# A change to a kernel

A Trainium2 kernel in raw Bass. Each change is traced through the code before it is run; then its result is given, and at the end why.

## The inputs

From the reference program:

~~~python
kernel_name = 'mk_seq_preln_d1_jaxref_r4_5e5b03'
~~~

The reference program's inputs, by name, type and shape:

~~~text
L0_attn_hidden_states: float32 [2, 2048, 256]
L0_attn_Wq: float32 [256, 256]
L0_attn_bq: float32 [256]
L0_attn_Wk: float32 [256, 256]
L0_attn_bk: float32 [256]
L0_attn_Wv: float32 [256, 256]
L0_attn_bv: float32 [256]
L0_attn_Wo: float32 [768, 256]
L0_attn_bo: float32 [256]
L0_attn_Wg: float32 [256, 3]
L0_attn_bg: float32 [3]
L0_attn_Wc: float32 [1024, 256]
L0_attn_bc: float32 [256]
L0_attn_Ws: float32 [256, 1]
L0_attn_bs: float32 [1]
L0_ffn_ln1_w: float32 [256]
L0_ffn_ln2_w: float32 [256]
L0_ffn_wqkv: float32 [384, 256]
L0_ffn_wo: float32 [256, 256]
L0_ffn_gate_w: float32 [8, 256]
L0_ffn_w13: float32 [8, 1024, 256]
L0_ffn_w2: float32 [8, 256, 512]
~~~

## The kernel

This version passes the check below. Parts that the changes do not touch are left out, as marked.

~~~python
from contextlib import ExitStack
import concourse.bass as bass
import numpy as np
from concourse import mybir
F32 = mybir.dt.float32
BF16 = mybir.dt.bfloat16
I32 = mybir.dt.int32
U32 = mybir.dt.uint32
ALU = mybir.AluOpType
ACT = mybir.ActivationFunctionType
AX = mybir.AxisListType
P = 128
B, L, H = 2, 2048, 256
C = H // P
T = B * L // P
TB = L // P
# ... lines 17 to 21 left out
SCALE = 0.25
NH, NKV, HD = 16, 4, 16
GRP = NH // NKV
QKVW = (NH + 2 * NKV) * HD
E = 8
FFN = 512
NEG = -1e30
class Names(dict):
    def __getattr__(self, name):
        return self[name]
class Chain:
    def __init__(self, eng, sem, base=0):
        self.eng, self.sem, self.base, self.k = eng, sem, base, 0
# ... lines 35 to 47 left out
def build(nc, x, Wq, bq, Wk, bk, Wv, bv, Wo, bo, Wg, bg, Wc, bc, Ws, bs,
          ln1_w, ln2_w, wqkv, wo, gate_w, w13, w2, cos_t, sin_t, out):
    with ExitStack() as whole:
        def sb(name, shape, dt=F32, ctx=whole):
            return ctx.enter_context(nc.sbuf_tensor(name, shape, dt))
        def ps(name, shape, dt=F32, ctx=whole):
            return ctx.enter_context(nc.psum_tensor(name, shape, dt))
        stage_sems = []
        def sem(name):
            stage_sems.append(nc.alloc_semaphore(name=name))
            return stage_sems[-1]
# ... lines 59 to 63 left out
        ident = sb("ident", [P, P])
        ones = sb("ones", [P, P])
        x1 = sb("x1", [P, T, H])
        halfpow = sb("halfpow", [P, 1])
        x_rows = x.rearrange("b (t p) h -> p (b t) h", p=P)
        with ExitStack() as layer1:
# ... lines 70 to 82 left out
            GS = sb1("GS", [P, T, 4])
# ... lines 84 to 90 left out
    x_rows, x1, base, xnT, ident, ones, GS = v.x_rows, v.x1, v.base, v.xnT, v.ident, v.ones, v.GS
    G = 4
    with ExitStack() as ctx:
        stats = sb("stats", [P, 2, G, 6], F32, ctx)
        mv = sb("mv", [P, 2, G, 2], F32, ctx)
# ... lines 96 to 98 left out
        pT = ps("pT", [P, 2, 2, C, P], F32, ctx)
        pG = ps("pG", [P, 512], F32, ctx)
        x_in = [sem(f"x_in{k}") for k in range(G)]
        w_in, small_in, const0, const1 = sem("w_in"), sem("small_in"), sem("const0"), sem("const1")
# ... lines 103 to 108 left out
            def _(sp):
                def load(i, k):
                    sp.dma_start(x1[:, i * G + k, :], x_rows[:, i * G + k, :]).then_inc(x_in[k], 16)
                for k in range(G):
                    load(0, k)
                with sp.Fori(1, T // G) as i:
                    for k in range(G):
                        sp.wait_ge(x_in[k], 16 * i)
                        load(i, k)
# ... lines 118 to 209 left out
    base, xnT, ident, ones, GS = v.base, v.xnT, v.ident, v.ones, v.GS
# ... lines 211 to 232 left out
                def _(sp):
                    sp.wait_ge(s32_out, 1)
                    for b in range(B):
                        sp.dma_start(srow[b:b + 1, :].rearrange("a (t n) -> a t n", n=P),
                                     S32[b * TB:(b + 1) * TB, :]).then_inc(srow_in, 16)
                    sp.wait_ge(srow_in, 16 * B)
# ... lines 239 to 345 left out
            prob = sb("prob", [P, 2, 512], F32, c3)
# ... lines 347 to 364 left out
                def _(pool):
                    nc.gpsimd.iota(iota_i[:, :], pattern=[[1, P]], base=0, channel_multiplier=0).then_inc(iota_in, 1)
                    pool.wait_ge(iota_in, 1)
                    nc.gpsimd.tensor_copy(iota_f[:, :], iota_i[:, :]).then_inc(iota_done, 1)
                    pool.wait_ge(sel_mm, B)
                    for t in list(range(0, TB * B, CT)):
                        last = nc.gpsimd.tensor_tensor(base[:, t:t + CT, :], base[:, t:t + CT, :],
                                                       v.bo_b[:, :].unsqueeze(1).to_broadcast([P, CT, H]), ALU.add)
                        last.then_inc(bo_in, 1)
# ... lines 374 to 522 left out
def stage4(nc, layer, sb, ps, sem, env):
    v = Names(env)
    base, xnT, ident, GS, x1 = v.base, v.xnT, v.ident, v.GS, v.x1
    HALF = WIN // 2
    TOK = TB * WIN + HALF
    CW = TOK // 3
# ... lines 529 to 535 left out
    with ExitStack() as ctx:
# ... lines 537 to 546 left out
        stats = sb("stats4", [P, 2, 6], F32, ctx)
        mv = sb("mv4", [P, 2, 2], F32, ctx)
# ... lines 549 to 551 left out
        pS = ps("pS4", [P, 2, 512], F32, ctx)
        pPT = ps("pPT4", [P, 512], F32, ctx)
        pO = ps("pO4", [P, 2, 512], F32, ctx)
# ... lines 555 to 558 left out
        with nc.Block() as block:
            @block.gpsimd
            def _(pool):
                nc.gpsimd.memset(block_p[:, :, :], 0.0).then_inc(s.zero4, 1)
                for t in range(T):
                    k = t % 2
                    pool.wait_ge(s.z_mv, t + 1)
                    nc.gpsimd.tensor_scalar(rstd[:, k, 0:1], mv[:, k, 1:2], 0.25, 1e-6, ALU.mult, ALU.add).then_inc(s.pow_in, 1)
                    pool.wait_ge(s.pow_in, t + 1)
                    if t >= 2:
                        pool.wait_ge(s.x1_out, t - 1)
                    nc.gpsimd.tensor_tensor(rstd[:, k, 1:2], rstd[:, k, 0:1], v.halfpow[:, :], ALU.pow).then_inc(s.z_rstd, 1)
# ... lines 571 to 644 left out
            def _(act):
                def projected(n):
                    b, g, w, m = pieces[n]
                    act.wait_ge(s.qk_mm, n + 1)
                    dst = (kT if w else qT)[:, m, b, g * CW:(g + 1) * CW]
                    if w:
                        nc.scalar.activation(dst, pQK[:, n % 2, 0:CW], ACT.Identity, bias=v.bqk[:, 1, m:m + 1]).then_inc(s.qk_out, 1)
                    else:
                        nc.scalar.activation(dst, pQK[:, n % 2, 0:CW], ACT.Identity, bias=bqs[:, m:m + 1],
                                             scale=SCALE).then_inc(s.qk_out, 1)
# ... lines 655 to 683 left out
            def _(dve):
# ... lines 685 to 718 left out
                def norm(t):
# ... lines 720 to 724 left out
                    nc.vector.scalar_tensor_tensor(out=x1[:, t, :], in0=z[:, k, :], scalar=rstd[:, k, 1:2],
                                                   in1=x1[:, t, :], op0=ALU.mult, op1=ALU.add).then_inc(s.x1_out, 1)
                nc.vector.tensor_scalar(bqs[:, :], v.bqk[:, 0, :], SCALE, None, ALU.mult).then_inc(s.bq_in, 1)
                dve.wait_ge(s.wvT_mm, 1)
                nc.vector.tensor_copy(wvT[:, :, :].rearrange("p m h -> p (m h)"), pO[:, 0, :]).then_inc(s.wvT_out, 1)
                dve.wait_ge(s.wvo_mm, 1)
                nc.vector.tensor_copy(wvo[:, :, :].rearrange("p c h -> p (c h)"), pO[:, 1, :]).then_inc(s.wvo_out, 1)
# ... lines 732 to 745 left out
def stages_layer2(nc, whole, sb, ps, sem, env):
    v = Names(env)
    with ExitStack() as late:
        ln2_b = sb("ln2_b", [P, H], F32, late)
        woT = sb("woT", [P, C, H], F32, late)
        gwT = sb("gwT", [P, C, E], F32, late)
        pad_at = sb("pad_at", [P, E], I32, late)
        mv5 = sb("mv5", [P, T, 2], F32, late)
        jrow_i = sb("jrow_i", [P, NTAB], I32, late)
        jrow, ej, before, rowf = (sb(n, [P, NTAB], F32, late) for n in ("jrow", "ej", "before", "rowf"))
        steps = sb("steps", [P, T], F32, late)
        padf, ntile, ends = (sb(n, [P, E], F32, late) for n in ("padf", "ntile", "ends"))
        counts = sb("counts", [P, E], F32, late)
        tile_expert, tile_in = (sb(n, [P, NTAB], I32, late) for n in ("tile_expert", "tile_in"))
        queue = nc.dram_tensor("queue", [E * CAP + P, REC], F32).ap()
# ... lines 761 to 767 stand in the diff
            w2T = sb("w2T", [P, FFN // P, E * H], F32, att)
            stage7(nc, sb, ps, sem, locals(), v)
# ... lines 770 to 942 stand in the diff
ROWS = NPART * HD
CH = L // 512
# ... lines 945 to 948 left out
NG = B * NKV
KSTEPS = [(c, kt) for c in range(CH) for kt in key_order(c)]
STEPS = [(gi, c, kt) for gi in range(NG) for c, kt in KSTEPS]
# ... lines 952 to 957 stand in the diff
    items = []
    for gi in range(NG):
        for c in range(CH):
# ... lines 961 to 965 left out
        at = items.index(("M", k))
# ... lines 967 to 972 left out
def schedule():
    items = background()
    done, total = [], 0
    for item in items:
        total += cost(item)
        done.append(total)
    ends, now = [], 0
    for gi, c, kt in STEPS:
# ... lines 981 to 988 stand in the diff
        while hull and hull[-1][0] == x:
            hull.pop()
# ... lines 991 to 997 stand in the diff
        if x >= hull[-1][0]:
            level = total
# ... lines 1000 to 1004 left out
        at = upto
    assert at == len(items)
    return before, beside
def contexts(s):
    if s >= 1 and STEPS[s - 1][2] == 0 and s > 1:
        return [CH * STEPS[s - 2][0] + STEPS[s - 2][1]]
    return []
class Plan:
# ... lines 1013 to 1018 stand in the diff
        self.bank, self.clear, self.count = {}, {}, {}
        counts = {"copied": 0, "mrow_out": 0, "unit_max": 0, "o_put": 0}
        last = [None] * BANKS
        for n, item in enumerate(order):
            by = {"K": "copied", "Q": "copied", "M": "mrow_out", "U": "unit_max", "O": "o_put"}[item[0]]
# ... lines 1024 to 1027 left out
        for k in range(CH * NG):
            self.units_through[k] = max(self.count[x] for x in order if x[0] == "U" and CH * x[1] + x[3] // 4 == k)
        self.last_unit = {x: CH * x[1] + x[3] // 4 for x in order
# ... lines 1031 to 1039 stand in the diff
        mask_row = sb("mask_row", [P, 512], F32, ctx)
        junk = sb("junk6", [P, 2, 512], BF16, ctx)
        mask_kq = sb("mask_kq", [P, P], BF16, ctx)
        Qt = sb("Qt", [P, TB, GRP, ROWS], BF16, ctx)
        Kt = sb("Kt", [P, TB, ROWS], BF16, ctx)
        rem = sb("rem", [P, 2, TB, GRP * HD], F32, ctx)
        KT = sb("KT", [P, 2, L], BF16, ctx)
        QT = sb("QT", [P, 2, GRP, L], BF16, ctx)
        VV = sb("VV", [P, 2, TB, 32], F32, ctx)
        prob = sb("prob6", [P, 3, GRP, 512], F32, ctx)
        mx = sb("mx", [P, GRP, TB, CH], F32, ctx)
        mneg = sb("mneg", [P, 2, 4, GRP], F32, ctx)
        mrem = sb("mrem", [P, 2, 4, GRP], F32, ctx)
        mpart = sb("mpart", [P, TB, GRP, 3], BF16, ctx)
# ... lines 1054 to 1068 stand in the diff
                now = src if part == 0 else rests[part - 1]
                ch.link(ns.tensor_copy(parts(at[0]), now), apart=True)
                for n in at[1:]:
                    ns.tensor_copy(parts(n), parts(at[0])).then_inc(copied, 1)
                if part < 2:
                    ch.link(ns.tensor_tensor(rests[part], now, parts(at[0]), ALU.subtract), apart=True)
        def split_queries(ns, ch, copied, t0, g, room):
            q = QKV[:, t0:t0 + TB, g * GRP * HD:(g + 1) * GRP * HD].rearrange("p t (h d) -> p t h d", d=HD)
            split(ns, ch, copied, q, lambda n: Qt[:, :, :, n * HD:(n + 1) * HD], PARTS_Q,
                  [r.rearrange("p t (h d) -> p t h d", d=HD) for r in room])
# ... lines 1079 to 1084 stand in the diff
                    sp.wait_ge(s.mrow_out, k + 1)
                    if k >= 2:
                        sp.wait_ge(mrow_in[k % 2], 64 * (k // 2))
                    for h in range(GRP):
                        sp.dma_start(QT[ROWS:ROWS + 3, par, h, cols], mrow[3 * h:3 * h + 3, cols]).then_inc(mrow_in[k % 2], 16)
                for n in range(2):
                    sp.wait_ge(mrow_in[n], 32 * CH * NG)
            @block.gpsimd
            def _(pool):
                nc.gpsimd.memset(mask_row[:, :], 0.0).then_inc(s.zero, 1)
                nc.gpsimd.memset(VV[:, :, :, :], 0.0).then_inc(s.zero, 1)
                nc.gpsimd.tensor_copy(identb[:, :], ident[:, :]).then_inc(s.masks_b, 1)
# ... lines 1097 to 1099 left out
                nc.gpsimd.memset(VV[:, :, :, HD:HD + 1], 1.0).then_inc(s.vv_init, 1)
                nc.gpsimd.memset(maskf[:, :], 0.0).then_inc(s.zero, 1)
                pool.wait_ge(s.zero, 3)
                nc.gpsimd.affine_select(out=maskf[:, :], in_=maskf[:, :], compare_op=ALU.is_ge, fill=NEG, base=0,
# ... lines 1104 to 1111 stand in the diff
                    if gi >= 1:
# ... lines 1113 to 1120 stand in the diff
                def values_in(gi):
                    t0, g = gi // NKV * TB, gi % NKV
# ... lines 1123 to 1125 left out
                    nc.gpsimd.tensor_copy(VV[:, gi % 2, :, 0:HD], QKV[:, t0:t0 + TB, at:at + HD]).then_inc(s.vparts, 1)
                def maxima_parts(k):
                    tiles = slice(4 * (k % CH), 4 * (k % CH) + 4)
                    pool.wait_ge(s.nmax, k + 1)
                    if k >= CH:
                        pool.wait_ge(s.m_mm, k - CH + 1)
# ... lines 1132 to 1134 left out
                    mch.link(nc.gpsimd.tensor_copy(mpart[:, tiles, :, 1], mrem[:, 0]))
                    mch.link(nc.gpsimd.tensor_tensor(mrem[:, 1], mrem[:, 0], mpart[:, tiles, :, 1], ALU.subtract))
# ... lines 1137 to 1153 stand in the diff
                        pe.wait_ge(s[name], count)
                    return plan.bank[item]
                def beside(item):
                    kind = item[0]
                    bank = take(item)
                    if kind == "M":
                        k = item[1]
                        pe.wait_ge(s.mparts, k + 1)
                        for j in range(4):
                            src = mpart[:, 4 * (k % CH) + j, :, :].rearrange("p h a -> p (h a)")
# ... lines 1164 to 1167 left out
                    if kind in "KQ":
                        f = item[-1]
                        if kind == "K" or gi == 0:
                            pe.wait_ge(s.qchain, 10 * gi + 5)
                            pe.wait_ge(s.kparts, 6 * gi + 3)
                        if kind == "Q":
                            pe.wait_ge(s.qchain, 10 * gi + 10)
                            pe.wait_ge(s.kparts, 6 * gi + 6)
                        for j in range(8):
                            t = 8 * f + j
                            src = Kt[:, t, :] if kind == "K" else Qt[:, t, item[2], :]
# ... lines 1179 to 1183 left out
                    if part == 0 and qt % 8 == 0:
                        pe.wait_ge(s.copied, plan.count[("Q", gi, h, qt // 8)])
# ... lines 1186 to 1189 left out
                def pair(n, pr, between):
# ... lines 1191 to 1194 left out
                    if kt == 0 and pr == 0:
                        pe.wait_ge(mrow_in[c % 2], 64 * ((CH * gi + c) // 2) + 64)
                    for hh in range(2):
                        h = 2 * pr + hh
                        p = GRP * n + h
                        if p >= NSC:
                            pe.wait_ge(s.head_exp, p - NSC + 1)
# ... lines 1202 to 1210 left out
                def values(n):
                    gi, c, kt = STEPS[n]
                    lo = max(0, kt - 4 * c) * P
                    pe.wait_ge(s.head_exp, GRP * n + GRP)
                    if kt == 0:
                        if n:
                            pe.wait_ge(s.o_out, CH * gi + c)
# ... lines 1218 to 1223 left out
                def chunk_out(k):
                    pe.wait_ge(s.o_out, k + 1)
                    bank = take(("O", k))
# ... lines 1227 to 1234 stand in the diff
                for n in range(len(STEPS)):
                    extra = plan.beside[n]
# ... lines 1237 to 1253 left out
                        chunk_out(k)
                values(last_step)
# ... lines 1256 to 1262 stand in the diff
                        par = item[1] % 2
                        act.wait_ge(s.turn_mm, plan.count[item])
                        cols = slice(item[-1] * 1024, item[-1] * 1024 + 1024)
                        dst = KT[0:ROWS, par, cols] if item[0] == "K" else QT[0:ROWS, par, item[2], cols]
                        nc.scalar.copy(dst, pMb[bank][0:ROWS, :]).then_inc(s.copied, 1)
                    if item[0] == "M":
                        k = item[1]
                        act.wait_ge(s.m_mm, k + 1)
                        if k >= CH:
# ... lines 1272 to 1279 stand in the diff
                    p = GRP * n + h
                    if n >= 3 and h == 0:
                        act.wait_ge(s.pv, n - 2)
                    act.wait_ge(s.head_mm, p + 1)
                    nc.scalar.activation(prob[:, n % 3, h, lo:512], pS[:, p % NSC, lo:512], ACT.Exp,
                                         scale=SCALE).then_inc(s.head_exp, 1)
                for h in range(GRP):
                    exponential(0, h)
                for n in range(len(STEPS)):
                    extra = plan.beside[n]
                    for place, head in enumerate((0, 1, None, 2, 3)):
                        for x in extra[place * len(extra) // 5:(place + 1) * len(extra) // 5]:
                            beside(x)
                        if n + 1 < len(STEPS) and head is not None:
# ... lines 1294 to 1305 stand in the diff
                dve.sem_inc(s.kparts, 3)
                def beside(item):
# ... lines 1308 to 1310 left out
                    dve.wait_ge(s.unit_mm, plan.count[item])
                    w = unit_width(qt, part)
                    if part == qt // 4:
                        if plan.count[item] <= 2:
                            dve.wait_ge(s.masks, 1)
                        else:
                            dve.wait_ge(s.unit_max, plan.count[item] - 2)
# ... lines 1318 to 1323 left out
                    if item in plan.last_unit:
                        k = plan.last_unit[item]
                        c = k % CH
                        dve.wait_ge(s.unit_max, plan.count[item])
# ... lines 1328 to 1332 left out
                def chunk(k, n):
# ... lines 1334 to 1336 left out
                    nc.vector.tensor_copy(oS[:, :], pO[:, :]).then_inc(s.o_out, 1)
# ... lines 1338 to 1363 left out
NTAB = MAXT + 2
def stage7(nc, sb, ps, sem, env, base_env):
    v, u = Names(env), base_env
    x1, ident, ones, QKV = u.x1, u.ident, u.ones, v.QKV
    w13T, w2T = v.w13T, v.w2T
    G = 4
    NQ = T // G
    LATE = NQ + 3
    R = 4
    RP = 3
# ... lines 1374 to 1376 left out
    with ExitStack() as ctx:
        mv = v.mv5
# ... lines 1379 to 1387 left out
        raw = sb("raw8", [P, R, 512], F32, ctx)
# ... lines 1389 to 1402 left out
        both = sb("both7", [P, 2, G, E], F32, ctx)
# ... lines 1404 to 1410 left out
        pW = ps("pW8", [P, RP, 512], F32, ctx)
# ... lines 1412 to 1418 left out
        raw_in = [sem(f"r_raw_in{k}") for k in range(R)]
# ... lines 1420 to 1424 left out
        with nc.Block() as block:
# ... lines 1426 to 1449 left out
            def _(pool):
                def root1(q):
                    four = slice(G * q, G * q + G)
# ... lines 1453 to 1456 left out
                def root2(q):
                    four = slice(G * q, G * q + G)
# ... lines 1459 to 1464 left out
                def residual(q):
                    pool.wait_ge(s.x2, G * q + G)
                    pool.wait_ge(s.xl, G * q + G)
                    four = slice(G * q, G * q + G)
# ... lines 1469 to 1508 left out
            def _(pe):
# ... lines 1510 to 1516 left out
                def project(i):
                    pe.wait_ge(s.aT_out, i + 1)
                    if i >= 2:
                        pe.wait_ge(s.x2, 2 * i - 2)
                    for j in range(2):
                        for c in range(C):
                            last = nc.tensor.matmul(pX[:, 2 * (i % 2) + j, :], aT[:, i % 2, j, c, :], v.woT[:, c, :],
                                                    start=(c == 0), stop=(c == C - 1))
                        last.then_inc(s.proj, 1)
# ... lines 1526 to 1595 left out
            def _(act):
# ... lines 1597 to 1607 left out
                def normal(q):
# ... lines 1609 to 1612 left out
                    for t in range(G * q, G * q + G):
                        nc.scalar.activation(xl[:, t % G, :], x1[:, t, :], ACT.Identity, bias=mv[:, t, 0:1],
                                             scale=rstd[:, 1, t:t + 1]).then_inc(s.xl, 1)
# ... lines 1616 to 1790 left out
def stage8(nc, sb, ps, sem, env, base_env):
    v, u = Names(env), base_env
    ident = u.ident
    with ExitStack() as ctx:
        w13T, w2T = v.w13T, v.w2T
        with ExitStack() as c2:
            FC = FFN // P
            R = 4
# ... lines 1799 to 1830 left out
                def _(sp):
                    def load(j, k):
                        row = sp.value_load(v.tile_in[0:1, bass.ds(j, 1)], min_val=0, max_val=E * CAP)
                        sp.dma_start(xq[:, k, :], v.queue[bass.ds(row, P), :]).then_inc(xq_in[k], 16)
                    for k in range(R):
                        load(k, k)
                    with sp.Fori(0, MAXT // R - 1) as i:
                        for k in range(R):
                            wait_apart(sp, s.x_T, R * i + k + 1)
                            wait_apart(sp, s.tail_in, R * i + k + 1)
                            load(R * i + k + R, k)
# ... lines 1842 to 1866 left out
                    def turn(j, k, i):
                        pe.wait_ge(xq_in[k], 16 * i + 16)
                        pe.wait_ge(s.x_out, j + 1)
                        for c in range(C):
                            last = nc.tensor.transpose(pX[:, c, :], xq[:, k, c * P:(c + 1) * P], ident[:, :])
                        last.then_inc(s.x_T, 1)
# ... lines 1873 to 1969 left out
        def _(sp):
            out_rows = u.out.rearrange("b l h -> (b l h)").rearrange("(a n) -> a n", a=P)
            acc_rows = v.acc[0:B * L, :].rearrange("l h -> (l h)").rearrange("(a n) -> a n", a=P)
            sp.dma_start(out_rows, acc_rows).then_inc(put, 16)
            sp.wait_ge(put, 16)
# ... lines 1975 to 1980 left out
def kernel(**inputs):
# ... lines 1982 to 1988 left out
    for name, a in arrays.items():
        args.append(nc.dram_tensor(name, a.shape, mybir.dt.from_np(a.dtype), kind="ExternalInput").ap())
    args.append(nc.dram_tensor("out_0_dram", (B, L, H), F32, kind="ExternalOutput").ap())
# ... lines 1992 to 1994 left out
~~~

## The check

Each version is built for the chip and then run in the instruction-level simulator with its race detector on. The run must end, and the outputs must be finite and agree with the reference within bounds. A version can fail by a data race, a semaphore race, a deadlock, NaN or inf, wrong values, a read of memory that it has not written, or a refusal by the build. The simulator fills memory that was never written with NaN and refuses most reads of bytes that still belong to an earlier tile.

## Change 1, to the kernel above

~~~diff
--- before.py
+++ after.py
@@ -761,7 +761,6 @@
         acc = nc.dram_tensor("acc", [B * L + P, H], F32).ap()
         with ExitStack() as att:
             QKV = sb("QKV", [P, T, QKVW], F32, att)
-            stage5(nc, sb, ps, sem, locals(), v)
             stage6(nc, sb, ps, sem, locals(), v)
             v.free_semaphores()
             w13T = sb("w13T", [P, C, E * 2 * FFN], F32, att)
@@ -770,173 +769,6 @@
             v.free_semaphores()
             stage8(nc, sb, ps, sem, locals(), v)
         stage9(nc, sb, ps, sem, locals(), v)
-def stage5(nc, sb, ps, sem, env, base_env):
-    v, u = Names(env), base_env
-    x1, ident, QKV = u.x1, u.ident, v.QKV
-    G = 4
-    NQ = T // G
-    NP = T // 2
-    QK = (NH + NKV) * HD
-    with ExitStack() as ctx:
-        ln1_b = sb("ln1_b", [P, H], F32, ctx)
-        wqkvT = sb("wqkvT", [P, C, QKVW], F32, ctx)
-        raw = sb("raw5", [P, 6, H], F32, ctx)
-        scaled = sb("scaled5", [P, 3, H], F32, ctx)
-        wsum = sb("wsum5", [P, 2, 3], F32, ctx)
-        cosb = sb("cosb", [P, TB, HD // 2], F32, ctx)
-        sinb = sb("sinb", [P, TB, HD // 2], F32, ctx)
-        stats = sb("stats5", [P, T, 6], F32, ctx)
-        mv = v.mv5
-        vare = sb("vare5", [P, T], F32, ctx)
-        rms = sb("rms5", [P, T], F32, ctx)
-        xT = sb("xT5", [P, 2, 2, C, P], F32, ctx)
-        byc = sb("byc5", [P, 2, 2, QK], F32, ctx)
-        bys = sb("bys5", [P, 2, 2, QK], F32, ctx)
-        pT = ps("pT5", [P, 2, 2, C, P], F32, ctx)
-        pQ = ps("pQ5", [P, 4, 512], F32, ctx)
-        pW = ps("pW5", [P, 2, 512], F32, ctx)
-        names = ("raw_in", "small_in", "ln_in", "w_times", "w_mean", "w_ready", "wT_mm", "wT_out", "stats", "mv", "vare",
-                 "rms", "xT_mm", "xT_out", "qkv_mm", "qkv_out")
-        s = Names({n: sem("q_" + n) for n in names})
-        turned, by_cos, by_sin = ([sem(f"q_{n}{k}") for k in range(2)] for n in ("turned", "by_cos", "by_sin"))
-        def rotate(eng, ns, side, n):
-            t = 2 * n + side
-            k = n % 2
-            pos = t % TB
-            eng.wait_ge(s.qkv_out, t + 1)
-            if n >= 2:
-                eng.wait_ge(turned[side], n - 1)
-            src = QKV[:, t, 0:QK].rearrange("p (n d) -> p n d", d=8)
-            for done, dst, table in ((by_cos, byc, cosb), (by_sin, bys, sinb)):
-                ns.tensor_tensor(dst[:, side, k, :].rearrange("p (n d) -> p n d", d=8), src,
-                                 table[:, pos, :].unsqueeze(1).to_broadcast([P, QK // 8, 8]),
-                                 ALU.mult).then_inc(done[side], 1)
-            eng.wait_ge(by_cos[side], n + 1)
-            eng.wait_ge(by_sin[side], n + 1)
-            o = QKV[:, t, 0:QK].rearrange("p (n a d) -> p n a d", a=2, d=8)
-            yc, ys = (y[:, side, k, :].rearrange("p (n a d) -> p n a d", a=2, d=8) for y in (byc, bys))
-            ns.tensor_tensor(o[:, :, 0, :], yc[:, :, 0, :], ys[:, :, 1, :], ALU.subtract)
-            ns.tensor_tensor(o[:, :, 1, :], yc[:, :, 1, :], ys[:, :, 0, :], ALU.add).then_inc(turned[side], 1)
-        with nc.Block() as block:
-            @block.sync
-            def _(sp):
-                sp.dma_start(ln1_b[:, :], u.ln1_w.partition_broadcast(P)).then_inc(s.ln_in, 16)
-                sp.dma_start(raw[:, 0:3, :], u.wqkv.rearrange("(t p) h -> p t h", p=P)).then_inc(s.raw_in, 16)
-                sp.dma_start(raw[:, 3:5, :], u.wo.rearrange("(t p) h -> p t h", p=P)).then_inc(s.raw_in, 16)
-                sp.dma_start(raw[0:E, 5, :], u.gate_w).then_inc(s.raw_in, 16)
-                sp.dma_start(v.ln2_b[:, :], u.ln2_w.partition_broadcast(P)).then_inc(s.small_in, 16)
-                sp.dma_start(cosb[:, :, :], u.cos_t.rearrange("(t p) n -> p t n", p=P)).then_inc(s.small_in, 16)
-                sp.dma_start(sinb[:, :, :], u.sin_t.rearrange("(t p) n -> p t n", p=P)).then_inc(s.small_in, 16)
-            @block.tensor
-            def _(pe):
-                def turn(i):
-                    if i >= 2:
-                        pe.wait_ge(s.xT_out, i - 1)
-                    for j in range(2):
-                        for c in range(C):
-                            last = nc.tensor.transpose(pT[:, i % 2, j, c, :], x1[:, 2 * i + j, c * P:(c + 1) * P],
-                                                       ident[:, :])
-                    last.then_inc(s.xT_mm, 1)
-                def project(i):
-                    pe.wait_ge(s.xT_out, i + 1)
-                    for j in range(2):
-                        t = 2 * i + j
-                        if t >= 4:
-                            pe.wait_ge(s.qkv_out, t - 3)
-                        for c in range(C):
-                            last = nc.tensor.matmul(pQ[:, t % 4, 0:QKVW], xT[:, i % 2, j, c, :], wqkvT[:, c, :],
-                                                    start=(c == 0), stop=(c == C - 1))
-                        last.then_inc(s.qkv_mm, 1)
-                turn(0)
-                turn(1)
-                pe.wait_ge(s.raw_in, 48)
-                for n in range(6):
-                    rows = E if n == 5 else P
-                    if n < 3:
-                        pe.wait_ge(s.w_ready, n + 1)
-                    src = scaled[:, n, :] if n < 3 else raw[0:rows, n, :]
-                    for c in range(C):
-                        k = 2 * n + c
-                        if k >= 2:
-                            pe.wait_ge(s.wT_out, k - 1)
-                        nc.tensor.transpose(pW[:, k % 2, 0:rows], src[:, c * P:(c + 1) * P],
-                                            ident[0:rows, 0:rows]).then_inc(s.wT_mm, 1)
-                pe.wait_ge(s.wT_out, 12)
-                for i in range(NP):
-                    project(i)
-                    if i + 2 < NP:
-                        turn(i + 2)
-            @block.scalar
-            def _(act):
-                def turned_out(i):
-                    act.wait_ge(s.xT_mm, i + 1)
-                    if i >= 2:
-                        act.wait_ge(s.qkv_mm, 2 * i - 2)
-                    nc.scalar.copy(xT[:, i % 2], pT[:, i % 2]).then_inc(s.xT_out, 1)
-                def projected(t):
-                    act.wait_ge(s.rms, t // G + 1)
-                    act.wait_ge(s.qkv_mm, t + 1)
-                    nc.scalar.activation(QKV[:, t, :], pQ[:, t % 4, 0:QKVW], ACT.Copy,
-                                         scale=rms[:, t:t + 1]).then_inc(s.qkv_out, 1)
-                turned_out(0)
-                turned_out(1)
-                for i in range(NP):
-                    projected(2 * i)
-                    projected(2 * i + 1)
-                    if i + 2 < NP:
-                        turned_out(i + 2)
-            @block.gpsimd
-            def _(pool):
-                def root(q):
-                    four = slice(G * q, G * q + G)
-                    pool.wait_ge(s.mv, G * q + G)
-                    nc.gpsimd.tensor_scalar(vare[:, four], mv[:, four, 1], 1.0 + 1e-5, 1e-10, ALU.mult,
-                                            ALU.add).then_inc(s.vare, 1)
-                    pool.wait_ge(s.vare, q + 1)
-                    nc.gpsimd.tensor_tensor(rms[:, four], vare[:, four], u.halfpow[:, :].to_broadcast([P, G]),
-                                            ALU.pow).then_inc(s.rms, 1)
-                root(0)
-                root(1)
-                pool.wait_ge(s.small_in, 48)
-                for n in range(NP):
-                    rotate(pool, nc.gpsimd, 1, n)
-                    if n % 2 == 0 and n // 2 + 2 < NQ:
-                        root(n // 2 + 2)
-            @block.vector
-            def _(dve):
-                def moments(q):
-                    for t in range(G * q, G * q + G):
-                        nc.vector.bn_stats(stats[:, t, :], x1[:, t, :]).then_inc(s.stats, 1)
-                    for t in range(G * q, G * q + G):
-                        dve.wait_ge(s.stats, t + 1)
-                        nc.vector.bn_aggr(mv[:, t, :], stats[:, t, :]).then_inc(s.mv, 1)
-                moments(0)
-                dve.wait_ge(s.ln_in, 16)
-                dve.wait_ge(s.raw_in, 48)
-                for n in range(3):
-                    nc.vector.tensor_tensor_reduce(scaled[:, n, :], raw[:, n, :], ln1_b[:, :], 1.0, 0.0, ALU.mult, ALU.add,
-                                                   wsum[:, 0, n:n + 1]).then_inc(s.w_times, 1)
-                dve.wait_ge(s.w_times, 3)
-                nc.vector.tensor_scalar(wsum[:, 1, :], wsum[:, 0, :], 1.0 / H, None, ALU.mult).then_inc(s.w_mean, 1)
-                dve.wait_ge(s.w_mean, 1)
-                for n in range(3):
-                    nc.vector.tensor_scalar(scaled[:, n, :], scaled[:, n, :], wsum[:, 1, n:n + 1], None,
-                                            ALU.subtract).then_inc(s.w_ready, 1)
-                k = 0
-                for n in range(6):
-                    for c in range(C):
-                        dve.wait_ge(s.wT_mm, k + 1)
-                        rows = E if n == 5 else P
-                        dst = (wqkvT[:, c, n * P:(n + 1) * P] if n < 3 else v.woT[:, c, (n - 3) * P:(n - 2) * P]
-                               if n < 5 else v.gwT[:, c, :])
-                        nc.vector.tensor_copy(dst, pW[:, k % 2, 0:rows]).then_inc(s.wT_out, 1)
-                        k += 1
-                moments(1)
-                dve.wait_ge(s.small_in, 48)
-                for n in range(NP):
-                    rotate(dve, nc.vector, 0, n)
-                    if n % 2 == 0 and n // 2 + 2 < NQ:
-                        moments(n // 2 + 2)
 PARTS_Q = (0, 0, 1, 1, 0, 2)
 PARTS_K = (0, 1, 0, 1, 2, 0)
 NPART = len(PARTS_Q)
@@ -952,6 +784,7 @@
 BANKS = 4
 NSC = 3
 LEAD = 4
+NP = T // 2
 def first_step(k):
     return len(KSTEPS) * (k // CH) + KSTEPS.index((k % CH, 0))
 def background():
@@ -981,8 +814,8 @@
         now += 512 - max(0, kt - 4 * c) * P + 64
         ends.append(now)
     through = [done[items.index(("M", k))] for k in range(CH * NG)]
-    points = [(0.0, through[0])]
-    for k in range(1, CH * NG):
+    points = [(0.0, through[1])]
+    for k in range(2, CH * NG):
         points.append((float(ends[max(0, first_step(k) - LEAD)]), through[k]))
     hull = []
     for x, y in points:
@@ -991,7 +824,7 @@
         while len(hull) >= 2 and (hull[-1][1] - hull[-2][1]) * (x - hull[-2][0]) <= (y - hull[-2][1]) * (hull[-1][0] - hull[-2][0]):
             hull.pop()
         hull.append((x, y))
-    before = [x for x, d in zip(items, done) if d <= through[0]]
+    before = [x for x, d in zip(items, done) if d <= through[1]]
     beside, at = [], len(before)
     for x in ends:
         upto = at
@@ -1013,6 +846,14 @@
     def __init__(self):
         self.before, self.beside = schedule()
         order = list(self.before)
+        units = self.before[1 + GRP:]
+        self.front = [("P", i) for i in range(NP // 2, NP // 2 + 3)] + self.before[:1 + GRP]
+        late = [("P", i) for i in range(NP // 2 + 3, NP)]
+        for n, item in enumerate(units):
+            if late and n % (len(units) // (NP // 2 - 2)) == 0:
+                self.front.append(late.pop(0))
+            self.front.append(item)
+        assert not late
         for s in range(len(STEPS)):
             order += self.beside[s] + [("O", k) for k in contexts(s)]
         order.append(("O", CH * NG - 1))
@@ -1031,9 +872,12 @@
                           if x[0] == "U" and self.count[x] == self.units_through[CH * x[1] + x[3] // 4]}
 def stage6(nc, sb, ps, sem, env, base_env):
     v, u = Names(env), base_env
-    QKV, ident = v.QKV, u.ident
+    x1, QKV, ident, mv = u.x1, v.QKV, u.ident, v.mv5
     plan = Plan()
     NS_ = len(KSTEPS)
+    G = 4
+    NQ = T // G
+    QK = (NH + NKV) * HD
     with ExitStack() as ctx:
         identb = sb("identb", [P, P], BF16, ctx)
         maskf = sb("maskf", [P, P], F32, ctx)
@@ -1054,15 +898,47 @@
         mrow = sb("mrow", [GRP * 3, L], BF16, ctx)
         oS = sb("oS", [P, 512], F32, ctx)
         den = sb("den", [P, 4, GRP], F32, ctx)
+        wqkvT = sb("wqkvT", [P, C, QKVW], F32, ctx)
+        cosb = sb("cosb", [P, TB, HD // 2], F32, ctx)
+        sinb = sb("sinb", [P, TB, HD // 2], F32, ctx)
+        stats = sb("stats5", [P, T, 6], F32, ctx)
+        vare = sb("vare5", [P, T], F32, ctx)
+        rms = sb("rms5", [P, T], F32, ctx)
+        wsum = sb("wsum5", [P, 2, 3], F32, ctx)
+        byc_pool = sb("byc_pool", [P, QK], F32, ctx)
+        bys_pool = sb("bys_pool", [P, QK], F32, ctx)
+        room = prob[:, :, :, :].rearrange("p r a n -> p (r a n)")
+        xT = room[:, 0:1024].rearrange("p (i j c n) -> p i j c n", i=2, j=2, c=C)
+        byc_dve, bys_dve = room[:, 1024:1024 + QK], room[:, 1024 + QK:1024 + 2 * QK]
+        scaled = room[:, 2048:2048 + 3 * H].rearrange("p (n h) -> p n h", n=3)
+        raw = room[:, 3072:3072 + 6 * H].rearrange("p (n h) -> p n h", n=6)
+        ln1_b = room[:, 4608:4608 + H]
         pS = ps("pS6", [P, NSC, 512], F32, ctx)
         pO = ps("pO6", [P, 512], F32, ctx)
         pM = ps("pM6", [P, BANKS, 512], F32, ctx)
         pMb = [pM[:, k, :].bitcast(BF16) for k in range(BANKS)]
+        pT = pO[:, :].rearrange("p (j c n) -> p j c n", j=2, c=C)
         names = ("zero", "masks", "masks_b", "kparts", "vparts", "turn_mm", "copied", "unit_mm", "unit_max", "nmax",
                  "mparts", "m_mm", "mrow_out", "head_mm", "head_exp", "pv", "o_out", "o_mm", "den_out", "o_put",
                  "vv_init", "ones_in", "qchain", "mchain", "first_chain", "first_copied")
         s = Names({n: sem("c_" + n) for n in names})
+        fnames = ("raw_in", "small_in", "ln_in", "w_times", "w_mean", "w_ready", "wT_mm", "wT_out", "stats", "mv", "vare",
+                  "rms", "xT_mm", "xT_out", "qkv_mm", "qkv_out", "turned_dve", "turned_pool", "by_dve", "by_pool")
+        f = Names({n: sem("q_" + n) for n in fnames})
         mrow_in = [sem(f"c_mrow_in{n}") for n in range(2)]
+        def rotate(eng, ns, t, nth, byc, bys, by, turned):
+            eng.wait_ge(f.qkv_out, t + 1)
+            if nth:
+                eng.wait_ge(turned, nth)
+            src = QKV[:, t, 0:QK].rearrange("p (n d) -> p n d", d=8)
+            for dst, table in ((byc, cosb), (bys, sinb)):
+                ns.tensor_tensor(dst.rearrange("p (n d) -> p n d", d=8), src,
+                                 table[:, t % TB, :].unsqueeze(1).to_broadcast([P, QK // 8, 8]), ALU.mult).then_inc(by, 1)
+            eng.wait_ge(by, 2 * nth + 2)
+            o = QKV[:, t, 0:QK].rearrange("p (n a d) -> p n a d", a=2, d=8)
+            yc, ys = (y.rearrange("p (n a d) -> p n a d", a=2, d=8) for y in (byc, bys))
+            ns.tensor_tensor(o[:, :, 0, :], yc[:, :, 0, :], ys[:, :, 1, :], ALU.subtract)
+            ns.tensor_tensor(o[:, :, 1, :], yc[:, :, 1, :], ys[:, :, 0, :], ALU.add).then_inc(turned, 1)
         def split(ns, ch, copied, src, parts, slots, rests):
             for part in range(3):
                 at = [n for n in range(NPART) if slots[n] == part]
@@ -1079,6 +955,13 @@
         with nc.Block() as block:
             @block.sync
             def _(sp):
+                sp.dma_start(ln1_b, u.ln1_w.partition_broadcast(P)).then_inc(f.ln_in, 16)
+                sp.dma_start(raw[:, 0:3, :], u.wqkv.rearrange("(t p) h -> p t h", p=P)).then_inc(f.raw_in, 16)
+                sp.dma_start(raw[:, 3:5, :], u.wo.rearrange("(t p) h -> p t h", p=P)).then_inc(f.raw_in, 16)
+                sp.dma_start(raw[0:E, 5, :], u.gate_w).then_inc(f.raw_in, 16)
+                sp.dma_start(v.ln2_b[:, :], u.ln2_w.partition_broadcast(P)).then_inc(f.small_in, 16)
+                sp.dma_start(cosb[:, :, :], u.cos_t.rearrange("(t p) n -> p t n", p=P)).then_inc(f.small_in, 16)
+                sp.dma_start(sinb[:, :, :], u.sin_t.rearrange("(t p) n -> p t n", p=P)).then_inc(f.small_in, 16)
                 sp.wait_ge(s.ones_in, 1)
                 for k in range(CH * NG):
                     par, cols = (k // CH) % 2, slice(512 * (k % CH), 512 * (k % CH) + 512)
@@ -1104,8 +987,33 @@
                                         pattern=[[1, P]], channel_multiplier=-1).then_inc(s.masks, 1)
                 pool.wait_ge(s.masks, 2)
                 nc.gpsimd.tensor_copy(mask_kq[:, :], maskf[:, :]).then_inc(s.masks_b, 1)
+                pool.wait_ge(s.masks_b, 2)
+                nc.gpsimd.memset(KT[ROWS:ROWS + 3, :, :], 1.0).then_inc(s.ones_in, 1)
                 pool.wait_ge(s.vv_init, 1)
+                pool.wait_ge(s.ones_in, 1)
                 ch = Chain(pool, s.qchain)
+                def root(q):
+                    four = slice(G * q, G * q + G)
+                    pool.wait_ge(f.mv, G * q + G)
+                    nc.gpsimd.tensor_scalar(vare[:, four], mv[:, four, 1], 1.0 + 1e-5, 1e-10, ALU.mult,
+                                            ALU.add).then_inc(f.vare, 1)
+                    pool.wait_ge(f.vare, q + 1)
+                    nc.gpsimd.tensor_tensor(rms[:, four], vare[:, four], u.halfpow[:, :].to_broadcast([P, G]),
+                                            ALU.pow).then_inc(f.rms, 1)
+                def turn(t):
+                    nth = t // 2 if t < TB else t - TB // 2
+                    rotate(pool, nc.gpsimd, t, nth, byc_pool[:, :], bys_pool[:, :], f.by_pool, f.turned_pool)
+                root(0)
+                root(1)
+                pool.wait_ge(f.small_in, 48)
+                for n in range(TB // 2):
+                    turn(2 * n + 1)
+                    if n % 2 == 0:
+                        root(n // 2 + 2)
+                root(6)
+                root(7)
+                pool.wait_ge(f.turned_dve, TB // 2)
+                pool.wait_ge(f.turned_pool, TB // 2)
                 mch = Chain(pool, s.mchain)
                 def prepare(gi):
                     t0, g = gi // NKV * TB, gi % NKV
@@ -1113,8 +1021,9 @@
                         pool.wait_ge(s.turn_mm, 10 * gi)
                     ch.at(10 * gi)
                     k = QKV[:, t0:t0 + TB, NH * HD + g * HD:NH * HD + (g + 1) * HD]
-                    split(nc.gpsimd, ch, s.kparts, k, lambda n: Kt[:, :, n * HD:(n + 1) * HD], PARTS_K,
-                          [rem[:, r, :, 0:HD] for r in range(2)])
+                    rests = [rem[:, r, :, 0:HD] if gi else oS[:, r * TB * HD:(r + 1) * TB * HD].rearrange(
+                        "p (t d) -> p t d", d=HD) for r in range(2)]
+                    split(nc.gpsimd, ch, s.kparts, k, lambda n: Kt[:, :, n * HD:(n + 1) * HD], PARTS_K, rests)
                     if gi >= 1:
                         split_queries(nc.gpsimd, ch, s.kparts, t0, g, [rem[:, r] for r in range(2)])
                         assert ch.k == 10
@@ -1137,17 +1046,47 @@
                     nc.gpsimd.tensor_copy(mpart[:, tiles, :, 2], mrem[:, 1]).then_inc(s.mparts, 1)
                 prepare(0)
                 values_in(0)
+                later = list(range(TB, T))
                 for k in range(CH * NG):
                     maxima_parts(k)
                     gi = k // CH + 1
                     if k % CH == 1 and gi < NG:
+                        if gi == NKV:
+                            pool.wait_ge(f.turned_pool, TB // 2 + TB)
+                        if gi == 1:
+                            pool.wait_ge(s.first_copied, 3)
+                            pool.wait_ge(s.first_chain, 5)
                         prepare(gi)
                     if k % CH == 3 and gi < NG:
                         values_in(gi)
+                    if k >= 1:
+                        for t in later[:2]:
+                            turn(t)
+                        del later[:2]
+                assert not later
             @block.tensor
             def _(pe):
-                pe.wait_ge(s.masks_b, 2)
-                pe.wait_ge(s.ones_in, 1)
+                def turn(i):
+                    if i:
+                        pe.wait_ge(f.xT_out, i)
+                    for j in range(2):
+                        for c in range(C):
+                            last = nc.tensor.transpose(pT[:, j, c, :], x1[:, 2 * i + j, c * P:(c + 1) * P], ident[:, :])
+                    last.then_inc(f.xT_mm, 1)
+                def project(i):
+                    pe.wait_ge(f.xT_out, i + 1)
+                    for j in range(2):
+                        t = 2 * i + j
+                        if t >= NSC:
+                            pe.wait_ge(f.qkv_out, t - NSC + 1)
+                        for c in range(C):
+                            last = nc.tensor.matmul(pS[:, t % NSC, 0:QKVW], xT[:, i % 2, j, c, :], wqkvT[:, c, :],
+                                                    start=(c == 0), stop=(c == C - 1))
+                        last.then_inc(f.qkv_mm, 1)
+                def projected_pair(i):
+                    if i + 1 < NP:
+                        turn(i + 1)
+                    project(i)
                 def take(item):
                     if plan.clear[item] is not None:
                         name, count = plan.clear[item]
@@ -1227,8 +1166,31 @@
                     for j in range(4):
                         last = nc.tensor.transpose(pM[:, bank, j * P:(j + 1) * P], oS[:, j * P:(j + 1) * P], ident[:, :])
                     last.then_inc(s.o_mm, 1)
-                for item in plan.before:
-                    beside(item)
+                turn(0)
+                pe.wait_ge(f.raw_in, 48)
+                for n in range(6):
+                    rows = E if n == 5 else P
+                    if n < 3:
+                        pe.wait_ge(f.w_ready, n + 1)
+                    src = scaled[:, n, :] if n < 3 else raw[0:rows, n, :]
+                    for c in range(C):
+                        k = 2 * n + c
+                        if k >= 2:
+                            pe.wait_ge(f.wT_out, k - 1)
+                        nc.tensor.transpose(pM[:, k % 2, 0:rows], src[:, c * P:(c + 1) * P],
+                                            ident[0:rows, 0:rows]).then_inc(f.wT_mm, 1)
+                pe.wait_ge(f.wT_out, 12)
+                for i in range(NP // 2):
+                    projected_pair(i)
+                pe.wait_ge(s.masks_b, 2)
+                pe.wait_ge(s.ones_in, 1)
+                for item in plan.front:
+                    if item[0] == "P":
+                        projected_pair(item[1])
+                    else:
+                        beside(item)
+                pe.wait_ge(f.qkv_out, T)
+                pe.wait_ge(f.xT_out, NP)
                 pair(0, 0, lambda: None)
                 pair(0, 1, lambda: None)
                 last_step = len(STEPS) - 1
@@ -1256,7 +1218,6 @@
                 chunk_out(CH * NG - 1)
             @block.scalar
             def _(act):
-                act.wait_ge(s.vv_init, 1)
                 def beside(item):
                     bank = plan.bank[item]
                     if item[0] in "KQ":
@@ -1272,8 +1233,30 @@
                             act.wait_ge(mrow_in[k % 2], 64 * ((k - CH) // 2) + 64)
                         cols = slice(512 * (k % CH), 512 * (k % CH) + 512)
                         nc.scalar.copy(mrow[:, cols], pMb[bank][0:3 * GRP, 0:512]).then_inc(s.mrow_out, 1)
-                for item in plan.before:
-                    beside(item)
+                def turned_out(i):
+                    act.wait_ge(f.xT_mm, i + 1)
+                    if i >= 2:
+                        act.wait_ge(f.qkv_mm, 2 * i - 2)
+                    nc.scalar.copy(xT[:, i % 2], pT[:, :, :, :]).then_inc(f.xT_out, 1)
+                def projected(t):
+                    act.wait_ge(f.rms, t // G + 1)
+                    act.wait_ge(f.qkv_mm, t + 1)
+                    nc.scalar.activation(QKV[:, t, :], pS[:, t % NSC, 0:QKVW], ACT.Copy,
+                                         scale=rms[:, t:t + 1]).then_inc(f.qkv_out, 1)
+                def projected_pair(i):
+                    if i + 1 < NP:
+                        turned_out(i + 1)
+                    projected(2 * i)
+                    projected(2 * i + 1)
+                turned_out(0)
+                for i in range(NP // 2):
+                    projected_pair(i)
+                act.wait_ge(s.vv_init, 1)
+                for item in plan.front:
+                    if item[0] == "P":
+                        projected_pair(item[1])
+                    else:
+                        beside(item)
                 def exponential(n, h):
                     gi, c, kt = STEPS[n]
                     lo = max(0, kt - 4 * c) * P
@@ -1294,12 +1277,47 @@
                             exponential(n + 1, head)
             @block.vector
             def _(dve):
-                nc.vector.memset(KT[ROWS:ROWS + 3, :, :], 1.0).then_inc(s.ones_in, 1)
+                def moments(q):
+                    for t in range(G * q, G * q + G):
+                        nc.vector.bn_stats(stats[:, t, :], x1[:, t, :]).then_inc(f.stats, 1)
+                    for t in range(G * q, G * q + G):
+                        dve.wait_ge(f.stats, t + 1)
+                        nc.vector.bn_aggr(mv[:, t, :], stats[:, t, :]).then_inc(f.mv, 1)
+                moments(0)
+                dve.wait_ge(f.ln_in, 16)
+                dve.wait_ge(f.raw_in, 48)
+                for n in range(3):
+                    nc.vector.tensor_tensor_reduce(scaled[:, n, :], raw[:, n, :], ln1_b, 1.0, 0.0, ALU.mult, ALU.add,
+                                                   wsum[:, 0, n:n + 1]).then_inc(f.w_times, 1)
+                dve.wait_ge(f.w_times, 3)
+                nc.vector.tensor_scalar(wsum[:, 1, :], wsum[:, 0, :], 1.0 / H, None, ALU.mult).then_inc(f.w_mean, 1)
+                dve.wait_ge(f.w_mean, 1)
+                for n in range(3):
+                    nc.vector.tensor_scalar(scaled[:, n, :], scaled[:, n, :], wsum[:, 1, n:n + 1], None,
+                                            ALU.subtract).then_inc(f.w_ready, 1)
+                k = 0
+                for n in range(6):
+                    for c in range(C):
+                        dve.wait_ge(f.wT_mm, k + 1)
+                        rows = E if n == 5 else P
+                        dst = (wqkvT[:, c, n * P:(n + 1) * P] if n < 3 else v.woT[:, c, (n - 3) * P:(n - 2) * P]
+                               if n < 5 else v.gwT[:, c, :])
+                        nc.vector.tensor_copy(dst, pM[:, k % 2, 0:rows]).then_inc(f.wT_out, 1)
+                        k += 1
+                moments(1)
+                dve.wait_ge(f.small_in, 48)
+                for n in range(TB // 2):
+                    rotate(dve, nc.vector, 2 * n, n, byc_dve, bys_dve, f.by_dve, f.turned_dve)
+                    if n % 2 == 0:
+                        moments(n // 2 + 2)
+                moments(6)
+                moments(7)
+                dve.wait_ge(f.turned_dve, TB // 2)
+                dve.wait_ge(f.turned_pool, TB // 2)
                 first = Chain(dve, s.first_chain)
-                spare = prob[:, 0:2, :, :].rearrange("p r a n -> p r (a n)")
-                split_queries(nc.vector, first, s.first_copied, 0, 0,
-                              [spare[:, r, 0:TB * GRP * HD].rearrange("p (t n) -> p t n", t=TB) for r in range(2)])
+                split_queries(nc.vector, first, s.first_copied, 0, 0, [rem[:, r] for r in range(2)])
                 dve.wait_ge(s.first_copied, 3)
+                assert first.k == 5
                 dve.wait_ge(s.qchain, 5)
                 dve.wait_ge(s.kparts, 3)
                 dve.sem_inc(s.qchain, 5)
~~~

### Trace

1. The hunks in order.
- `stage5` and its call go. Its block boundary before `stage6` goes, with the per-side semaphore lists.
- `NP = 16` becomes global. `schedule` puts items through `through[1]` into `before`.
- `Plan.front` interleaves `("P", 8..15)` with `before`.
- `stage6` gains `wqkvT`, `cosb`, `sinb`, `stats`, `vare`, `rms`, `wsum`, `byc_pool`, `bys_pool`. `xT`, `byc_dve`, `bys_dve`, `scaled`, `raw` and `ln1_b` alias `prob`. `pT` aliases `pO`, projections use `pS`, and weight transposes use `pM` banks 0 and 1. There are 20 new semaphores `f`.
- SP gains seven loads.
- Pool gains the `KT` memset, `root` and `turn`. The gi=0 rests move to `oS`, and tiles 16..31 are rotated inside the k loop.
- PE, ACT and DVE gain the projection front. The DVE rests move from `prob` to `rem`.

2. SBUF space, in bytes per partition.
- Outer: ident 512, ones 512, x1 32768, halfpow 4, QKV 32·384·4 = 49152, ln2_b 1024, woT 2048, gwT 64, mv5 256. Sum 86340, plus small tables.
- Old `stage6` has ROWS = 96: identb 256, maskf 512, mask_row 2048, junk 2048, mask_kq 256, Qt 12288, Kt 3072, rem 8192, KT 8192, QT 32768, VV 4096, prob 24576, mx 1024, mneg and mrem 256, mpart 384, mrow 4096, oS 2048, den 64. Sum 106176.
- New: 3072 + 512 + 512 + 768 + 128 + 128 + 24 + 1280 + 1280 = 7704.
- Total 200220, about 195.5 KiB, against the ≈208 KiB usable that the Trainium skill gives in "SBUF — State Buffer".
- PSUM stays at 3 + 1 + 4 = 8 banks. Lines 70 to 90 are left out, so any buffer kept alive there is not counted.

3. Do the aliases in `room` (6144 floats) overlap? xT covers 0..1024, byc_dve 1024..1344, bys_dve 1344..1664, scaled 2048..2816, raw 3072..4608, ln1_b 4608..4864. They are disjoint. `raw[0:E, 5]` is read only as `raw[0:rows, n, :]` with rows = 8.

4. Can the first `exponential` write `prob` while these views are still read?
- It waits on `head_mm`, which PE raises only after `pe.wait_ge(f.qkv_out, T)`. That value implies that every `project` read of xT completed, through `qkv_mm`.
- `raw` and `scaled` are closed by `wT_out` 12.
- DVE's reads of byc_dve end at `turned_dve` 8. DVE waits on that before `sem_inc(s.qchain, 5)`, and PE needs `qchain` 10 for the Q items of gi=0, which come before `pair(0, 0)`.

5. PSUM banks in the front.
- `pT` fills one bank. `turn(i)` waits `xT_out >= i`, so ACT's copy of pair i−1 is done.
- `turned_out(i)` waits `qkv_mm >= 2i-2`. For i=2 that is 2, so project(0) has left `xT[:, 0]`. For i=15 it is 28, project(13).
- `project` at t=3 waits `qkv_out >= 1` for bank 0. At t=31 it waits 29, which is tile 28 in bank 1.
- The first K item in `pM` follows `pe.wait_ge(f.wT_out, 12)`. `pO` passes to `values` after `pe.wait_ge(f.xT_out, NP)`.

6. `rotate` counts.
- DVE: nth = 0..7 with `by` targets 2..16.
- Pool: odd t < 16 gives nth 0..7, t = 16 gives 8 and t = 31 gives 23, so `turned_pool` ends at 24 = TB//2 + TB.
- Both increments of `by` are needed to reach 2·nth+2, and the next pair is held by `wait_ge(turned, nth)`.
- `later` drains two tiles per k for k = 1..8. `prepare(4)` comes at k = 13 after the wait for 24, and `values_in(4)` at k = 15 follows that wait.

7. Deadlock in the front?
- `projected(t)` needs `rms >= t//4+1`. Pool issues root(2..5) after turns 1, 5, 9 and 13. Root(2), needed at t=8, depends only on `qkv_out` 2 and moments(2), which follows DVE tile 0. Root(5) needs turn(13) and is first needed at t=20.
- Root(6) and root(7) follow turn(15). P8 to P10 need rms up to 6, meaning root(5), and do not wait on the K item.
- The K item needs Pool's `prepare(0)` and DVE's first split, and both need only tiles 0..15.
- Pool reaches turn(16) after `maxima_parts(1)` and `prepare(1)`, which waits `turn_mm >= 10`.
- The first K and four Q items are `before[:1 + GRP]`. The order of the rest is in lines 961 to 972, which are left out. Pool's turns from tile 16 on are awaited by nothing in the front, so a late turn(16) stalls no engine.

8. `assert not late`: five late pairs are placed at stride `len(units)//6`, which yields at least six slots once `len(units) >= 6`. The units for query tiles 0..7 over four heads give well above that.

9. The rests.
- DVE uses `rem` for gi=0, and Pool reuses it in `prepare(1)` after `first_copied >= 3` and `first_chain >= 5`.
- For PARTS_Q the links are 3 copies and 2 subtracts = 5, matching `assert first.k == 5`. The extra copies are 2 + 1 + 0 = 3.
- Pool's rests in `oS` span 0..256 and 256..512. Each is written by a subtract before the next part reads it.
- DVE's later `tensor_copy(oS, pO)` follows its `wait_ge(s.qchain, 5)` and `wait_ge(s.kparts, 3)`.

10. The moved `KT` memset covers partitions 96..98, now on GpSimd and in SBUF.
- Its value 1.0 is a legal operand. PE waits `ones_in` before the front.
- ACT writes only `KT[0:ROWS]`. SP still waits `ones_in`.
- `masks_b` reaches 2 from two Pool copies, and both waits need the full 2.

11. Semaphores with several increments.
- `raw_in` and `small_in` are awaited only at 48, the full count. The Trainium skill, "DMA: Bandwidth & Descriptors", states that only the full count means landed.
- `qchain` and `kparts`: DVE adds 5 and 3 only after Pool reaches 5 and 3, as before.
- Pool's gi=1 increments follow `turn_mm >= 10`, which needs the Q items and so `qchain` 10.
- Lines 59 to 63, which allocate and free semaphores, are left out. The merged stage holds 48, of the 256 that exist.

12. Reads of QKV by moved consumers.
- `values_in(0)` reads V of tiles 0..15. Pool waited `qkv_out >= 16` in turn(15).
- DVE's split reads tiles that Pool rotated, after `dve.wait_ge(f.turned_pool, TB // 2)`. Pool mirrors this with `turned_dve`.
- Output writes into QKV are in lines 1338 to 1363, left out. For batch 0 they touch tiles 0..15, while the late rotations touch 16..31.
- `ln2_b`, `woT`, `gwT` and `mv5` are still written in this block before `stage7`.

13. Weighing. No step reached a fault. The riskiest new access is the first `exponential` write into `prob` over xT and byc_dve. It is closed by `pe.wait_ge(f.qkv_out, T)` and the `turned_dve` → `qchain` chain. The residual risk lies in the unseen schedule lines and in the space total. The version is expected to pass.

Verdict before the run: it passes the check (chance of passing: 66 in 100).

### Result

The version passed the check. It also gave the right result on a Trainium2 chip.

## Why change 1 passed

A near version failed with a data race:

~~~text
RaceCondition: Serialization hazard (Pool instruction with Q7 core 0 writing SBUF partitions 96-111 then Pool instruction with Q7 core 6 writing SBUF partitions 96-111): the earlier instruction is Pool instruction #125 and engine Pool is only synchronized with Pool instructions through #124 when the current instruction issues; two Q7 cores both reading, or both writing, the same 16 SBUF partitions at the same time can corrupt data and hang the Pool engine (seen on trn2 hardware). Make the Pool engine wait for the earlier instruction's completion before it issues the current one.
Earlier instruction:
[cut]
~~~

From that version to this one:

~~~diff
--- before.py
+++ after.py
@@ -991,4 +991,5 @@
                 nc.gpsimd.memset(KT[ROWS:ROWS + 3, :, :], 1.0).then_inc(s.ones_in, 1)
                 pool.wait_ge(s.vv_init, 1)
+                pool.wait_ge(s.ones_in, 1)
                 ch = Chain(pool, s.qchain)
                 def root(q):
~~~

The weakest place is the `KT` memset that the change moves from DVE to Pool: `nc.gpsimd.memset(KT[ROWS:ROWS + 3, :, :], 1.0)`. ROWS = 6·16 = 96, so it writes only partitions 96..98.

The Trainium skill's "GPSIMD Engine Reference" says consecutive Pool instructions are no barrier between Q7 cores. The near version's message fits: core 0 writes 96-111 in #125, then core 6 writes 96-111, with Pool synchronized only through #124. #125 is this memset: the one line that the repair adds waits on `s.ones_in`, which no other printed line raises, and the wait for `masks_b` just before it accounts for #124. The later writer is likely the first 128-partition Pool write after it, the `tensor_scalar` into `vare` in `root(0)`; the message is cut before naming either.

The deciding rule is the message's: two cores writing the same 16 partitions need a completion wait, even for different tensors.

`pool.wait_ge(s.ones_in, 1)` holds Pool until the memset completes. On the other side, `pool.wait_ge(s.masks_b, 2)` stands before the memset and orders the `mask_kq` copy ahead of it; no run of a version without that wait is shown. In the earlier kernel the memset ran on DVE, so no Q7 core was involved. This version also gave the right result on the chip; no chip run of the near version is shown.

The trace in hindsight. The pass was forecast without its closest hazard. Step 10 checked the `KT` memset's consumers (PE, SP, ACT's disjoint rows) but not its Pool neighbours, and never cited `pool.wait_ge(s.ones_in, 1)`, the line the near version lacked. Step 13 therefore named the `prob` alias as the riskiest access; that check was sound.

Step 11's 48 is right as the stage's own count (`names` has 26, `mrow_in` 2 and `fnames` 20); what earlier stages still hold depends on left-out lines.

Step 7 is false where it says that the K item needs DVE's first split. For gi=0 PE waits for `qchain` 5 and `kparts` 3, which Pool's `prepare(0)` alone reaches; the Q items need DVE's split, through `qchain` 10 and `kparts` 6. Its "stalls no engine" holds only within the front: a late turn(16) holds Pool before `maxima_parts(2)`, and PE waits on that for M item 2. Neither makes a deadlock.

Steps 2, 7, 8, 11 and 12 rested on left-out lines. The result settles the space total, `assert not late` and the schedule order.

To carry over. When an instruction that writes a few partitions starting away from 0 is moved onto GpSimd, check that a wait or an explicit drain holds Pool until it completes before the next Pool instruction in which a different Q7 core writes the same 16-partition group, even in another tensor.
